# Pacing of the indirect row gathers issued from GpSimd, with a table of earlier completions per buffer

A Trainium2 kernel in raw Bass, reviewed for correctness before it was run.

## The reference

~~~python
import numpy as np
import jax
import jax.numpy as jnp
def _softmax(x, axis=-1):
    return jax.nn.softmax(x, axis=axis)
def _gelu(x):
    return jax.nn.gelu(x, approximate=True)
def _silu(x):
    return jax.nn.silu(x)
def _sigmoid(x):
    return jax.nn.sigmoid(x)
def _layernorm(x, axis=-1, eps=1e-05):
    m = jnp.mean(x, axis=axis, keepdims=True)
    v = jnp.var(x, axis=axis, keepdims=True)
    return (x - m) / jnp.sqrt(v + eps)
def _scatter_add(tgt, idx, src, axis=0):
    return tgt.at[idx].add(src)
def _segment_sum(src, seg, n):
    return jax.ops.segment_sum(src, seg, n)
kernel_name = 'mk_rec_standalone_d1_rec_r8_12985b'
def setup_inputs(seed: int=0):
    np.random.seed(seed)
    _w = jnp.asarray
    def _rec_inputs():
        import jax
        import jax.numpy as jnp
        _rk = jax.random.key(seed)
        r_ids = jax.random.randint(jax.random.fold_in(_rk, 1), (512, 32, 20), 0, 12500, jnp.int32)
        r_lengths = jax.random.randint(jax.random.fold_in(_rk, 2), (512, 32), 0, 21, jnp.int32)
        return (r_ids, r_lengths)
    r_ids, r_lengths = _rec_inputs()
    def _L0_rec_setup():
        import jax, jax.numpy as jnp
        import numpy as np
        B, F, V, L, E = (512, 32, 12500, 20, 64)
        key = jax.random.key(seed)
        k1, k2, k3 = jax.random.split(key, 3)
        ids = jax.random.randint(k1, (B, F, L), 0, V, dtype=jnp.int64)
        lengths = jax.random.randint(k2, (B, F), 0, L + 1, dtype=jnp.int64)
        tables = jax.random.normal(k3, (F, V, E), dtype=jnp.float32) * 0.02
        return {'ids': ids, 'lengths': lengths, 'tables': tables}
    _L0_rec_all = _L0_rec_setup()
    _L0_rec_in = {k: v for k, v in _L0_rec_all.items() if k in ('tables',)}
    del _L0_rec_all
    return {'r_ids': r_ids, 'r_lengths': r_lengths, 'L0_rec_tables': _L0_rec_in['tables']}
def reference(r_ids, r_lengths, L0_rec_tables):
    import jax
    import jax.numpy as jnp
    def _L0_rec_ref(ids, lengths, tables):
        import jax, jax.numpy as jnp
        import numpy as np
        B, F, V, L, E = (512, 32, 12500, 20, 64)
        F_, V_, E_ = tables.shape
        Bq, _, L_ = ids.shape
        flat = tables.reshape(F_ * V_, E_)
        offs = jnp.arange(F_, dtype=ids.dtype)[None, :, None] * V_
        emb = flat[ids + offs]
        mask = (jnp.arange(L_) < lengths[..., None]).astype(emb.dtype)
        pooled = jnp.einsum('bfle,bfl->bfe', emb, mask)
        out = pooled.reshape(Bq, F_ * E_)
        return jnp.nan_to_num(out)
    y = _L0_rec_ref(r_ids, r_lengths, L0_rec_tables)
    return y
_drawn_inputs = setup_inputs
def setup_inputs(seed=0):
    import zlib
    import numpy as np
    out = dict(_drawn_inputs(seed))
    spreads = {}
    factors = {}
    for name, (base, spread) in spreads.items():
        noise = np.random.default_rng([zlib.crc32(name.encode()), seed]).standard_normal(out[name].shape)
        drawn = base * np.exp(spread * noise) if base else spread * noise
        out[name] = jnp.asarray(drawn.astype(out[name].dtype))
    for name, factor in factors.items():
        out[name] = (out[name] * factor).astype(out[name].dtype)
    return out
~~~

## The kernel before

This version passed the check below.

~~~python
from contextlib import ExitStack
import concourse.bass as bass
from concourse import mybir
P = 128
M = 18
TRIO = 3
GROUP = 2 * TRIO
SETS = 2
PARTS = 3
CHUNKS = 7
PER_CHUNK = 6
PAIRS = PER_CHUNK // 2
AHEAD = 2
BUFFERS = 8
SLOTS = BUFFERS // 2
PUT_AT = 2
PARTED_AT = {0: 9, 1: 13, 2: 17, 3: 21, 4: 25, 5: 29}
PARTED_BY_VECTOR = {12: 6}
ADDS = (0, 5, 8, 13), (2, 6, 11)
FIRST_ADD = 2, 8
READ_FIRST, READ_SECOND, CLEAN = 1, CHUNKS + 1, CHUNKS + 3
SKIP = 1 << 22
DMA_SCRATCH = 15 * 1024
FMAX = 3.4028234663852886e38
MAGIC = 12582912.0
BYTE_UNIT = 2.0 ** -6
UPPER = 256.0
ALU = mybir.AluOpType
ACT = mybir.ActivationFunctionType
F32 = mybir.dt.float32
F16 = mybir.dt.float16
BF16 = mybir.dt.bfloat16
F8 = mybir.dt.float8e3
I16 = mybir.dt.int16
I32 = mybir.dt.int32
U8 = mybir.dt.uint8
AX_X = mybir.AxisListType.X
def geometry(B, V):
    J = -(-V // P)
    HALF = B // 2
    return J, HALF, 1 + CHUNKS * PER_CHUNK
def build_embedding_bag(nc, ids, lengths, tables, lookup_ids, lookup_lengths, lookup_place, ramps, triangle,
                        out_counted, out_gathered):
    B, F, L = ids.shape
    _, V, E = tables.shape
    J, HALF, GROUPS = geometry(B, V)
    G = F - M
    BLOCKS = B // P
    TILES = BLOCKS * G
    RANKS = TILES * P
    RECORD = L + 1
    WIDE = J * TRIO
    ROOM = -(-WIDE // 4) * 4
    JC = J // CHUNKS
    CE = JC * E
    HALVES = M * 2
    N = HALVES * GROUPS
    P_COLUMNS = GROUPS + 1
    LAST = GROUPS - 1
    EVICTIONS = 1 + CHUNKS * PAIRS
    LAST_BAGS = HALF - LAST * GROUP
    LAST_WORDS = LAST_BAGS // 2
    BODIES = TILES // BUFFERS
    STAGES = 2 * CHUNKS
    assert TILES % BUFFERS == 0 and BUFFERS % 2 == 0 and BODIES > 1
    assert J % CHUNKS == 0 and GROUPS * GROUP >= HALF and PER_CHUNK % 2 == 0 and CHUNKS * PER_CHUNK == LAST
    assert STAGES % AHEAD == 0 and P_COLUMNS % 2 == 0 and L < 32 and LAST_BAGS == 4 and 2 * EVICTIONS % SETS == 0
    assert TRIO * L <= 64 and WIDE <= 512 and HALF == 2 * P and 2 * PARTS * E <= 512
    assert (M - 1) * V + J * P <= F * V and F * V + SKIP < 1 << 24
    table_rows = tables.rearrange("f v e -> (f v) e")
    sorted_records = nc.dram_tensor("sorted_records", (RANKS, RECORD), I32, kind="Internal").ap()
    counted_bags = out_counted.rearrange("(h b) n -> h b n", h=2)
    counted_rows = counted_bags[:, 0:LAST * GROUP].rearrange("h (g x s) n -> g s h x n", x=2, s=TRIO)
    STORES = 2 * TRIO + LAST_WORDS
    added_at = {}
    for f in range(M):
        for stage in ADDS[f % 2]:
            if (f, stage) >= FIRST_ADD and len(added_at) < TILES:
                added_at[f, stage] = len(added_at)
    LEFT = len(added_at)
    with ExitStack() as ctx:
        def sb(name, shape, dt):
            return ctx.enter_context(nc.sbuf_tensor(name, shape, dt))
        def psum(name, shape, dt):
            return ctx.enter_context(nc.psum_tensor(name, shape, dt))
        def sem(name):
            return ctx.enter_context(nc.semaphore(name))
        count_words = [sb(f"counts{h}", [P, J * HALF // 4], I32) for h in range(2)]
        words = [w[:].bitcast(I16).rearrange("p (j w) -> p j w", w=HALF // 2) for w in count_words]
        counts = [w[:].bitcast(F8).rearrange("p (j w x) -> p j w x", w=HALF // 2, x=2) for w in count_words]
        table = sb("table", [P, PARTS, J * E], F32)
        onehot_p = sb("onehot_p", [P, AHEAD, PAIRS + 1, P, 2], BF16)
        onehot_j = sb("onehot_j", [P, AHEAD, PER_CHUNK + 1, ROOM], BF16)
        ramp = sb("ramp", [P, 2 * P + ROOM], F16)
        place = sb("place", [P, 2], F32)
        worth = sb("worth", [P, 2], F16)
        back_a_slot = sb("back_a_slot", [P, 1], F32)
        lane = sb("lane", [P, 1], I32)
        minus_eye = sb("minus_eye", [P, P], BF16)
        p_of = sb("p_of", [P, HALVES, P_COLUMNS], F16)
        j_of = sb("j_of", [P, N], F16)
        pooled = sb("pooled", [P, BLOCKS * E], F32)
        pooled_rows = pooled[:].rearrange("p (h x e) -> p h x e", h=2, x=2)
        row_now = sb("row_now", [P, BUFFERS, RECORD], I32)
        rows = sb("rows", [P, BUFFERS, L * E], F32)
        zeros = sb("zeros", [P, L * E], F32)
        records = sb("records", [P, TILES, RECORD], I32)
        gathered = sb("gathered", [P, BUFFERS * E], F32)
        place_now = sb("place_now", [P, BUFFERS], I32)
        rank = sb("rank", [P, TILES], I32)
        depth = sb("depth", [P, TILES], I32)
        arrival = sb("arrival", [P, TILES], I32)
        is_nan = sb("is_nan", [P, max(BLOCKS, SLOTS) * E], U8)
        FIRST_HALVES = slice(0, 2)
        OTHER_HALVES = slice(2, HALVES)
        def columns(halves):
            return slice(halves.start * GROUPS, halves.stop * GROUPS)
        lookups = rows[:].rearrange("p s n -> p (s n)")
        look_id, look_len = (lookups[:, k * N:(k + 1) * N].bitcast(I32) for k in range(2))
        work_a, work_b = (lookups[:, k * N:(k + 1) * N] for k in range(2, 4))
        scratch = count_words[1][:]
        at = [0]
        def piece(n, dt=I32):
            at[0] += n
            v = scratch[:, at[0] - n:at[0]]
            return v if dt == I32 else v.bitcast(dt)
        id_tile = piece(TILES * L).rearrange("p (k n) -> p k n", k=BLOCKS)
        len_tile = piece(TILES)
        first_row = piece(G * L).rearrange("p (f l) -> p f l", l=L)
        position = piece(G * L).rearrange("p (f l) -> p f l", l=L)
        masked = piece(G * L).rearrange("p (f l) -> p f l", l=L)
        value = piece(L + 1)
        last_rank = piece(TILES)
        length = piece(TILES, F32)
        has = piece((L + 1) * TILES, F32)
        until = piece((L + 1) * TILES, F32)
        before = piece(L + 1, F32)
        shift = piece(L + 1, F32)
        below = piece(L + 1, F32)
        rank_f, depth_f, arrival_f = piece(TILES, F32), piece(TILES, F32), piece(TILES, F32)
        halves = piece(P + L + 1).bitcast(F16)
        tri, has_sum, before_h = halves[:, 0:2 * P], halves[:, 2 * P:2 * P + L + 1], halves[:, 2 * P + L + 1:2 * (P + L + 1)]
        pairs = [psum(f"pairs{s}", [P, 2, 512], F32) for s in range(SETS)]
        rest = psum("rest", [P, 2, 512], F32)
        sums = [psum(f"sums{h}", [P, 512], F32) for h in range(2)]
        ramps_in = sem("ramps_in")
        first_lookups_in = sem("first_lookups_in")
        other_lookups_in = sem("other_lookups_in")
        lookups_read = sem("lookups_read")
        gather_ids_in = sem("gather_ids_in")
        triangle_in = sem("triangle_in")
        iotas_done = sem("iotas_done")
        prepared = sem("prepared")
        zeros_ready = sem("zeros_ready")
        table_in = [sem(f"table_in{c}") for c in range(CHUNKS)]
        rest_done = sem("rest_done")
        eye_ready = sem("eye_ready")
        rest_begun = sem("rest_begun")
        chunk_copied = sem("chunk_copied")
        rest_ready = sem("rest_ready")
        middle_ready = sem("middle_ready")
        low_ready = sem("low_ready")
        low_saved = sem("low_saved")
        parts_ready = sem("parts_ready")
        table_used = sem("table_used")
        onehots_ready = sem("onehots_ready")
        counted = sem("counted")
        counts_saved = sem("counts_saved")
        products_begun = sem("products_begun")
        sums_done = sem("sums_done")
        sums_read = sem("sums_read")
        pooled_scaled = sem("pooled_scaled")
        clean_step = sem("clean_step")
        pooled_ready = sem("pooled_ready")
        pooled_stored = sem("pooled_stored")
        lengths_in = sem("lengths_in")
        length_counts = sem("length_counts")
        ranked = sem("ranked")
        records_ready = sem("records_ready")
        records_out = sem("records_out")
        depths_ready = sem("depths_ready")
        buffer_ready = [sem(f"buffer_ready{k}") for k in range(BUFFERS)]
        rows_in = [sem(f"rows_in{k}") for k in range(BUFFERS)]
        fill_begun = sem("fill_begun")
        added = sem("added")
        gathered_ready = sem("gathered_ready")
        gathered_stored = [sem(f"gathered_stored{x}") for x in range(2)]
        def group(f, h, c, i):
            return f * (2 * GROUPS) + c * PER_CHUNK + (h * GROUPS + i + 1)
        def eviction(f, h, c, q):
            return f * (2 * EVICTIONS) + c * PAIRS + (h * EVICTIONS + q + 1)
        def eviction_at(stage, q):
            return eviction(stage // STAGES, stage // CHUNKS % 2, stage % CHUNKS, q)
        def slot(h, c, q):
            return (h * CHUNKS + c) * PAIRS + q
        by_vector = sorted(PARTED_BY_VECTOR.values())
        begun_in = {u: c for c, u in PARTED_AT.items()}
        PARTED = len(PARTED_AT)
        def parted(f, c):
            return f * PARTED + sorted(PARTED_AT).index(c) + 1
        def halves_of(c):
            return [slice(c * CE + x * CE // 2, c * CE + (x + 1) * CE // 2) for x in range(2)]
        def both_halves(part, c):
            return table[:, part, c * CE:(c + 1) * CE].rearrange("p (x n) -> p x n", x=2)
        def upper_halves(part):
            return table[:, part, :].bitcast(BF16).rearrange("p (n x) -> p n x", x=2)[:, :, 1]
        def lookup_group(c, i):
            return LAST if i < 0 else c * PER_CHUNK + i
        def onehot_set(h, c, i):
            return h % AHEAD if i < 0 else (h * CHUNKS + c) % AHEAD
        def buffer_p(i):
            return (0, 0) if i < 0 else (1 + i // 2, i % 2)
        def pair(h, c, q):
            return pairs[(h * EVICTIONS + c * PAIRS + q + 1) % SETS]
        def sorted_tile(t):
            return TILES - 1 - t // 2 if t % 2 == 0 else t // 2
        def column(t):
            return t % BUFFERS * BODIES + t // BUFFERS
        def known(n, below):
            return isinstance(n, int) and n < below
        block = ctx.enter_context(nc.Block())
        @block.sync
        def _(sp):
            first, other = columns(FIRST_HALVES), columns(OTHER_HALVES)
            sp.dma_start(place[:], lookup_place).then_inc(ramps_in, 16)
            sp.dma_start(look_id[:, first], lookup_ids[:, first]).then_inc(first_lookups_in, 16)
            sp.dma_start(look_len[:, first], lookup_lengths[:, first]).then_inc(first_lookups_in, 16)
            sp.dma_start(ramp[:, 0:2 * P + WIDE], ramps).then_inc(ramps_in, 16)
            def load(f, c):
                src = table_rows[f * V:f * V + J * P, :].rearrange("(p j) e -> p (j e)", j=J)
                sp.dma_start(table[:, 0, c * CE:(c + 1) * CE], src[:, c * CE:(c + 1) * CE]).then_inc(table_in[c], 16)
            def reload(f, c):
                if c < CHUNKS - 1:
                    sp.wait_ge(table_used, (f - 1) * (CHUNKS - 1) + c + 1)
                else:
                    sp.wait_ge(sums_done, 2 * f)
                load(f, c)
            def store(f):
                sp.wait_ge(pooled_ready, f + 1)
                for s in range(TRIO):
                    for h in range(2):
                        sp.dma_start(counted_rows[:, s, h, :, f * E:(f + 1) * E],
                                     pooled_rows[s:LAST * TRIO:TRIO, h]).then_inc(pooled_stored, 16)
                for w, there in enumerate((slice(LAST * GROUP, HALF, 3), slice(LAST * GROUP + 1, HALF - 1))):
                    sp.dma_start(counted_bags[:, there, f * E:(f + 1) * E],
                                 pooled_rows[LAST * TRIO + w:LAST * TRIO + w + 1]).then_inc(pooled_stored, 16)
            def fill_zeros(t):
                sp.dma_start(rows[:, t % BUFFERS, :], zeros[:]).then_inc(buffer_ready[t % BUFFERS], 16)
            def fill_records(t):
                s = sorted_tile(t)
                sp.dma_start(row_now[:, t % BUFFERS, :],
                             sorted_records[s * P:(s + 1) * P, :]).then_inc(buffer_ready[t % BUFFERS], 16)
            def refill(t):
                if t < TILES:
                    sp.wait_ge(added, t - BUFFERS + 1)
                    fill_zeros(t)
                    fill_records(t)
            for c in range(CHUNKS):
                load(0, c)
                if c == 2:
                    sp.dma_start(look_id[:, other], lookup_ids[:, other]).then_inc(other_lookups_in, 16)
                    sp.dma_start(look_len[:, other], lookup_lengths[:, other]).then_inc(other_lookups_in, 16)
            sp.wait_ge(zeros_ready, 1)
            sp.wait_ge(lookups_read, 1)
            for t in range(BUFFERS):
                fill_zeros(t)
            for f in range(1, M):
                for stage in range(STAGES):
                    if (f, stage) in added_at:
                        refill(added_at[f, stage] + BUFFERS)
                    if stage < CHUNKS:
                        reload(f, stage)
                    if (f, stage) == (1, CHUNKS):
                        sp.wait_ge(records_out, 16 * TILES)
                        for t in range(BUFFERS):
                            fill_records(t)
                    if stage == CLEAN + 1:
                        store(f - 1)
            for t in range(LEFT, TILES):
                refill(t + BUFFERS)
            store(M - 1)
            sp.wait_ge(pooled_stored, 16 * STORES * M)
        @block.gpsimd
        def _(pool):
            for out, pattern, base, by in (
                (value, [[1, L + 1]], 0, 0),
                (first_row, [[V, G], [0, L]], M * V, 0),
                (position, [[0, G], [1, L]], 0, 0),
                (records[:, :, L], [[P, TILES]], 0, 1),
                (lane[:], [[1, 1]], 0, 1),
            ) + tuple(
                (last_rank[:, column(k):column(k) + BODIES],
                 [[(sorted_tile(k + BUFFERS) - sorted_tile(k)) * P, BODIES]], sorted_tile(k) * P + P - 1, 0)
                for k in range(BUFFERS)
            ):
                nc.gpsimd.iota(out, pattern=pattern, base=base, channel_multiplier=by).then_inc(iotas_done, 1)
            last_row = pool.to_reg(F * V - 1)
            for k in range(BLOCKS):
                pool.wait_ge(records_ready, k + 1)
                for t in range(k * G, (k + 1) * G):
                    nc.gpsimd.indirect_dma_start(
                        out=sorted_records, out_offset=bass.IndirectOffsetOnAxis(ap=rank[:, t:t + 1], axis=0),
                        in_=records[:, t, :], in_offset=None).then_inc(records_out, 16)
            pool.wait_ge(depths_ready, 1)
            def gather(b, k):
                pool.wait_ge(buffer_ready[k], b * 32 + 32)
                pool.sem_inc(fill_begun, 1)
                n = pool.value_load(depth[0:1, bass.ds(b + column(k), 1)], min_val=1, max_val=L)
                with ExitStack() as deeper:
                    for l in range(L):
                        if l:
                            deeper.enter_context(pool.If(n > l))
                        nc.gpsimd.indirect_dma_start(
                            out=rows[:, k, l * E:(l + 1) * E], out_offset=None, in_=table_rows,
                            in_offset=bass.IndirectOffsetOnAxis(ap=row_now[:, k, l:l + 1], axis=0),
                            bounds_check=last_row, oob_is_err=False).then_inc(rows_in[k], 16)
            def put(b, x):
                pool.wait_ge(gathered_ready, b * 2 + (x + 1))
                pool.sem_inc(fill_begun, 1)
                for k in range(x * SLOTS, (x + 1) * SLOTS):
                    nc.gpsimd.indirect_dma_start(
                        out=out_gathered, out_offset=bass.IndirectOffsetOnAxis(ap=place_now[:, k:k + 1], axis=0),
                        in_=gathered[:, k * E:(k + 1) * E], in_offset=None).then_inc(gathered_stored[x], 16)
            def body(b, first):
                for k in range(BUFFERS):
                    if not first and k % SLOTS == PUT_AT:
                        put(b - 1, k // SLOTS)
                    gather(b, k)
            body(0, True)
            with pool.Fori(1, BODIES) as b:
                body(b, False)
            for x in range(2):
                put(BODIES - 1, x)
                pool.wait_ge(gathered_stored[x], 16 * SLOTS * BODIES)
        @block.scalar
        def _(act):
            act.dma_start(len_tile.rearrange("p (k f) -> p k f", k=BLOCKS),
                          lengths[:, M:F].rearrange("(k p) f -> p k f", p=P)).then_inc(lengths_in, 16)
            act.dma_start(tri, triangle).then_inc(triangle_in, 16)
            act.dma_start(id_tile, ids[:, M:F, :].rearrange("(k p) f l -> p k (f l)", p=P)).then_inc(gather_ids_in, 16)
            def save_counts(f, h, c, q):
                act.wait_ge(counted, eviction(f, h, c, q) + 1)
                if q < 0:
                    dst = words[h][:, :, LAST * TRIO:LAST * TRIO + LAST_WORDS]
                    src = pair(h, c, q)[:, 0, 0:WIDE].rearrange("p (j b) -> p j b", b=TRIO)[:, :, 0:LAST_WORDS]
                else:
                    g = lookup_group(c, 2 * q)
                    dst = words[h][:, :, g * TRIO:(g + 2) * TRIO].rearrange("p j (t b) -> p j t b", t=2)
                    src = pair(h, c, q)[:, :, 0:WIDE].rearrange("p t (j b) -> p j t b", b=TRIO)
                nc.scalar.activation(dst, src, ACT.Copy).then_inc(counts_saved, 1)
            def copy_chunk(f, c):
                if f == 0 and c == min(PARTED_AT):
                    act.wait_ge(rest_begun, 1)
                elif parted(f, c) > 1:
                    act.wait_ge(low_saved, parted(f, c) - 1)
                act.wait_ge(table_in[c], f * 16 + 16)
                nc.scalar.activation(rest[:, :, 0:CE // 2], both_halves(0, c), ACT.Copy).then_inc(chunk_copied, 1)
            def save_middle(f, c):
                act.wait_ge(rest_ready, parted(f, c))
                nc.scalar.activation(both_halves(1, c), rest[:, :, 0:CE // 2], ACT.Copy).then_inc(middle_ready, 1)
            def save_low(f, c):
                act.wait_ge(low_ready, parted(f, c))
                nc.scalar.activation(both_halves(2, c), rest[:, :, 0:CE // 2], ACT.Copy).then_inc(low_saved, 1)
            for f in range(M):
                for h in range(2):
                    save_counts(f, h, 0, -1)
                    for c in range(CHUNKS):
                        for q in range(PAIRS):
                            save_counts(f, h, c, q)
                            u = slot(h, c, q)
                            if u - 2 in begun_in:
                                save_low(f, begun_in[u - 2])
                            if u - 1 in begun_in:
                                save_middle(f, begun_in[u - 1])
                            if u in begun_in:
                                copy_chunk(f, begun_in[u])
        @block.tensor
        def _(pe):
            def count(f, h, c, q):
                n = eviction(f, h, c, q)
                free = n - (SETS - 2 if h == 0 and c == 0 and q < 1 else SETS - 1)
                if not known(free, 1):
                    pe.wait_ge(counts_saved, free)
                for x in range(1 if q < 0 else 2):
                    i = -1 if q < 0 else 2 * q + x
                    pe.wait_ge(onehots_ready, group(f, h, c, i) + 1)
                    s = onehot_set(h, c, i)
                    k, side = buffer_p(i)
                    last = nc.tensor.matmul(pair(h, c, q)[:, x, 0:WIDE], onehot_p[:, s, k, :, side],
                                            onehot_j[:, s, i + 1, 0:WIDE], start=True, stop=True)
                last.then_inc(counted, 1)
            parts = table[:].bitcast(BF16).rearrange("p t (j e x) -> p t j e x", e=E, x=2)
            def multiply(h, j0, j1):
                for j in range(j0, j1):
                    for k in range(HALF // P):
                        last = nc.tensor.matmul(sums[h][:, k * PARTS * E:(k + 1) * PARTS * E],
                                                counts[h][:, j, :, k], parts[:, :, j, :, 1],
                                                start=(j == 0 and k == 0), stop=(j == J - 1), skip_group_check=True)
                if j1 == J:
                    last.then_inc(sums_done, 1)
                elif h == 1 and j1 % JC == 0:
                    last.then_inc(table_used, 1)
            def begin_rest():
                pe.wait_ge(eye_ready, 1)
                pe.wait_ge(ramps_in, 32)
                for x in range(2):
                    last = nc.tensor.matmul(rest[:, x, :], minus_eye[:], ramp[:, 0:512], start=True, stop=True)
                last.then_inc(rest_begun, 1)
            def take_away(part, c, done):
                for x, half in enumerate(halves_of(c)):
                    last = nc.tensor.matmul(rest[:, x, 0:CE // 2], minus_eye[:], upper_halves(part)[:, half],
                                            start=False, stop=True, skip_group_check=True)
                last.then_inc(done, 1)
            def part_table(f, u):
                if u - 2 in begun_in:
                    pe.wait_ge(middle_ready, parted(f, begun_in[u - 2]))
                    take_away(1, begun_in[u - 2], low_ready)
                if u - 1 in begun_in:
                    pe.wait_ge(chunk_copied, parted(f, begun_in[u - 1]))
                    take_away(0, begun_in[u - 1], rest_ready)
            def phase(f, h, with_counts=True, with_products=True):
                if with_counts:
                    count(f, h, 0, -1)
                if with_products:
                    pe.wait_ge(counts_saved, eviction(f, h, 0, -1))
                    free = 2 * f + (h - 1)
                    if not known(free, 1):
                        pe.wait_ge(sums_read, free)
                    pe.sem_inc(products_begun, 1)
                for c in range(CHUNKS):
                    for q in range(PAIRS):
                        if with_counts:
                            count(f, h, c, q)
                        if with_products:
                            if h == 1 and q == 0:
                                if c in PARTED_AT:
                                    pe.wait_ge(low_saved, parted(f, c))
                                else:
                                    pe.wait_ge(parts_ready, f * (CHUNKS - PARTED) + by_vector.index(c) + 1)
                                pe.sem_inc(products_begun, 1)
                            multiply(1 - h, c * JC + q * JC // PAIRS, c * JC + (q + 1) * JC // PAIRS)
                        if with_counts:
                            part_table(f, slot(h, c, q))
            def rank_lengths():
                pe.wait_ge(triangle_in, 16)
                pe.wait_ge(length_counts, 1)
                nc.tensor.matmul(sums[0][:, 0:L + 1], tri[:, 0:P], has_sum, start=True, stop=False)
                nc.tensor.matmul(sums[0][:, 0:L + 1], tri[:, P:2 * P], before_h, start=False, stop=True)
                nc.tensor.matmul(sums[1][:, 0:L + 1], tri[:, P:2 * P], before_h, start=True, stop=True).then_inc(ranked, 1)
            rank_lengths()
            begin_rest()
            phase(0, 0, with_products=False)
            phase(0, 1)
            with pe.Fori(1, M) as f:
                for h in range(2):
                    phase(f, h)
            phase(M, 0, with_counts=False)
        @block.vector
        def _(dve):
            done = [0]
            def step(ins):
                done[0] += 1
                ins.then_inc(prepared, 1)
                dve.wait_ge(prepared, done[0])
            def rows_of_block(k):
                idx = records[:, k * G:(k + 1) * G, 0:L]
                lens = len_tile[:, k * G:(k + 1) * G].unsqueeze(2).to_broadcast([P, G, L])
                if k:
                    dve.wait_ge(records_ready, k)
                nc.vector.tensor_tensor(masked, position, lens, ALU.is_ge)
                step(nc.vector.tensor_tensor(idx, id_tile[:, k, :].rearrange("p (f l) -> p f l", l=L), first_row, ALU.add))
                nc.vector.scalar_tensor_tensor(out=idx, in0=masked, scalar=float(SKIP), in1=idx,
                                               op0=ALU.mult, op1=ALU.add).then_inc(records_ready, 1)
            def by_value(x):
                return x.rearrange("p (v t) -> p v t", t=TILES)
            def over_tiles(x):
                return x.unsqueeze(2).to_broadcast([P, L + 1, TILES])
            def count_lengths():
                step(nc.vector.tensor_scalar(length, len_tile, 0.0, float(L), ALU.max, ALU.min))
                step(nc.vector.tensor_tensor(by_value(has), length.unsqueeze(1).to_broadcast([P, L + 1, TILES]),
                                             over_tiles(value), ALU.is_equal))
                step(nc.vector.tensor_tensor_scan(until, has, has, 0.0, ALU.add, ALU.max))
                ends = by_value(until)[:, :, TILES - 1]
                nc.vector.memset(before[:, 0:1], 0.0)
                step(nc.vector.tensor_copy(before[:, 1:L + 1], ends[:, 0:L]))
                nc.vector.tensor_copy(before_h, before)
                nc.vector.tensor_tensor(has_sum, ends, before, ALU.subtract).then_inc(length_counts, 1)
            def rank_bags():
                dve.wait_ge(ranked, 1)
                step(nc.vector.scalar_tensor_tensor(out=shift, in0=sums[0][:, 0:L + 1], scalar=-1.0, in1=before,
                                                    op0=ALU.add, op1=ALU.subtract))
                nc.vector.tensor_copy(below, sums[1][:, 0:L + 1])
                step(nc.vector.tensor_tensor(by_value(until), by_value(until), over_tiles(shift), ALU.add))
                step(nc.vector.tensor_tensor(until, until, has, ALU.mult))
                step(nc.vector.tensor_reduce(out=rank_f, in_=until.rearrange("p (v t) -> p t v", t=TILES),
                                             axis=AX_X, op=ALU.add))
                nc.vector.tensor_copy(rank[:], rank_f)
            def find_depths():
                fits = has[:, 0:TILES * L].rearrange("p (t l) -> p t l", l=L)
                step(nc.vector.tensor_tensor(fits, below[:, 1:L + 1].unsqueeze(1).to_broadcast([P, TILES, L]),
                                             last_rank.unsqueeze(2).to_broadcast([P, TILES, L]), ALU.is_le))
                step(nc.vector.tensor_reduce(out=depth_f, in_=fits, axis=AX_X, op=ALU.add))
                step(nc.vector.tensor_scalar(depth_f, depth_f, 1.0, None, ALU.max))
                for k in range(BUFFERS):
                    mine = slice(column(k), column(k) + BODIES)
                    nc.vector.tensor_tensor_scan(arrival_f[:, mine], depth_f[:, mine], depth_f[:, mine], 0.0, ALU.add, ALU.max)
                step(nc.vector.tensor_copy(depth[:], depth_f))
                step(nc.vector.tensor_scalar(arrival[:], arrival_f, 16.0, None, ALU.mult))
                dve.sem_inc(depths_ready, 1)
            def columns_of_lookups(halves):
                part = columns(halves)
                a, b = work_a[:, part], work_b[:, part]
                step(nc.vector.tensor_scalar(a, look_id[:, part], 1.0 / J, 0.5 / J - 0.5, ALU.mult, ALU.add))
                step(nc.vector.tensor_scalar(b, a, MAGIC, MAGIC, ALU.add, ALU.subtract))
                nc.vector.tensor_copy(p_of[:, halves, 0:GROUPS], b.rearrange("p (h g) -> p h g", g=GROUPS))
                step(nc.vector.scalar_tensor_tensor(out=a, in0=b, scalar=-float(J), in1=look_id[:, part],
                                                    op0=ALU.mult, op1=ALU.add))
                step(nc.vector.tensor_scalar(b, a, float(TRIO), place[:, 1:2], ALU.mult, ALU.add))
                step(nc.vector.scalar_tensor_tensor(out=j_of[:, part], in0=look_len[:, part], scalar=place[:, 0:1], in1=b,
                                                    op0=ALU.is_gt, op1=ALU.mult))
                last = j_of[:, part].rearrange("p (h g) -> p h g", g=GROUPS)[:, :, LAST]
                step(nc.vector.tensor_scalar(last, last, back_a_slot[:], None, ALU.add))
            def weigh_lookups():
                moved = 2 * L - 0.5
                nc.vector.tensor_scalar(worth[:, 0:1], lane[:], 63.5, UPPER - 1, ALU.is_gt, ALU.mult)
                nc.vector.tensor_scalar(worth[:, 1:2], lane[:], moved, UPPER - 1, ALU.is_gt, ALU.mult)
                step(nc.vector.tensor_scalar(back_a_slot[:], lane[:], moved, None, ALU.is_gt))
                nc.vector.scalar_tensor_tensor(out=back_a_slot[:], in0=lane[:], scalar=63.5, in1=back_a_slot[:],
                                               op0=ALU.is_gt, op1=ALU.subtract)
                step(nc.vector.tensor_scalar(worth[:], worth[:], 1.0, None, ALU.add))
            def negate_eye():
                dve.wait_ge(ramps_in, 32)
                nc.vector.tensor_scalar(minus_eye[:], ramp_twice[:, :, 0], lane[:], -1.0, ALU.is_equal,
                                        ALU.mult).then_inc(eye_ready, 1)
            def prepare(c):
                if c == 0:
                    rank_bags()
                    dve.wait_ge(gather_ids_in, 16)
                if c < BLOCKS:
                    rows_of_block(c)
                elif c == BLOCKS:
                    find_depths()
                elif c == BLOCKS + 1:
                    dve.wait_ge(other_lookups_in, 32)
                    columns_of_lookups(OTHER_HALVES)
                    dve.sem_inc(lookups_read, 1)
            ramp_twice = ramp[:, 0:2 * P].rearrange("p (n x) -> p n x", x=2)
            def single(f, h):
                if f:
                    dve.wait_ge(counted, eviction(f - 1, h, 0, -1) + 1)
                n = (2 * f + h) * GROUPS + LAST
                s = onehot_set(h, 0, -1)
                nc.vector.tensor_scalar(onehot_p[:, s, 0, :, 0], ramp_twice[:, :, 0], p_of[:, 2 * f + h, LAST:LAST + 1], None,
                                        ALU.is_equal)
                nc.vector.tensor_scalar(onehot_j[:, s, 0, :], ramp[:, 2 * P:], j_of[:, n:n + 1], worth[:, 1:2],
                                        ALU.is_equal, ALU.mult).then_inc(onehots_ready, 1)
            def onehots(f, h, c, i):
                n = (2 * f + h) * GROUPS + lookup_group(c, i)
                s = onehot_set(h, c, i)
                if i % 2 == 0:
                    stage = f * STAGES + h * CHUNKS + c
                    if stage >= AHEAD:
                        dve.wait_ge(counted, eviction_at(stage - AHEAD, i // 2) + 1)
                    g = lookup_group(c, i)
                    nc.vector.tensor_tensor(onehot_p[:, s, 1 + i // 2, :, :], ramp_twice,
                                            p_of[:, 2 * f + h, g:g + 2].unsqueeze(1).to_broadcast([P, P, 2]), ALU.is_equal)
                nc.vector.tensor_scalar(onehot_j[:, s, i + 1, :], ramp[:, 2 * P:], j_of[:, n:n + 1], worth[:, 0:1],
                                        ALU.is_equal, ALU.mult).then_inc(onehots_ready, 1)
            cuts = [0]
            def cut_rest(f, c):
                sl = slice(c * CE, (c + 1) * CE)
                dve.wait_ge(table_in[c], f * 16 + 16)
                nc.vector.tensor_tensor(table[:, 1, sl], table[:, 0, sl], upper_halves(0)[:, sl],
                                        ALU.subtract).then_inc(rest_done, 1)
                cuts[0] += 1
            def cut_low(f, c):
                sl = slice(c * CE, (c + 1) * CE)
                dve.wait_ge(rest_done, cuts[0])
                nc.vector.tensor_tensor(table[:, 2, sl], table[:, 1, sl], upper_halves(1)[:, sl],
                                        ALU.subtract).then_inc(parts_ready, 1)
            cleaned = [0]
            def nan_to_num(x):
                w = x.shape[1]
                cleaned[0] += 2
                nc.vector.tensor_tensor(is_nan[:, 0:w], x, x, ALU.not_equal).then_inc(clean_step, 1)
                nc.vector.tensor_scalar(x, x, FMAX, -FMAX, ALU.min, ALU.max).then_inc(clean_step, 1)
                dve.wait_ge(clean_step, cleaned[0])
                return nc.vector.copy_predicated(x, is_nan[:, 0:w], zeros[:, 0:1].to_broadcast([P, w]))
            def read_sums(f, h):
                dve.wait_ge(sums_done, 2 * f + h + 1)
                if h == 0 and f:
                    dve.wait_ge(pooled_stored, f * 16 * STORES)
                nc.vector.tensor_reduce(
                    out=pooled[:, 2 * h * E:2 * (h + 1) * E].rearrange("p (k e) -> p k e", e=E),
                    in_=sums[h][:, 0:2 * PARTS * E].rearrange("p (k t e) -> p k e t", t=PARTS, e=E),
                    axis=AX_X, op=ALU.add).then_inc(sums_read, 1)
            def clean_pooled(f):
                dve.wait_ge(sums_read, 2 * f + 3)
                nc.vector.tensor_scalar(pooled[:], pooled[:], 1.0 / BYTE_UNIT, None, ALU.mult).then_inc(pooled_scaled, 1)
                dve.wait_ge(pooled_scaled, f + 1)
                nan_to_num(pooled[:]).then_inc(pooled_ready, 1)
            def add_rows(t):
                b, k = t // BUFFERS, t % BUFFERS
                if b and k % SLOTS == 0:
                    dve.wait_ge(gathered_stored[k // SLOTS], 16 * SLOTS * b)
                rows_then = dve.value_load(arrival[0:1, column(t):column(t) + 1], min_val=16, max_val=16 * L * BODIES)
                dve.wait_ge(rows_in[k], rows_then)
                nc.vector.tensor_reduce(out=gathered[:, k * E:(k + 1) * E],
                                        in_=rows[:, k, :].rearrange("p (l e) -> p e l", e=E),
                                        axis=AX_X, op=ALU.add)
                nc.vector.tensor_copy(place_now[:, k:k + 1], row_now[:, k, L:L + 1]).then_inc(added, 1)
                if (t + 1) % SLOTS == 0:
                    dve.wait_ge(added, t + 1)
                    x = k // SLOTS
                    nan_to_num(gathered[:, x * SLOTS * E:(x + 1) * SLOTS * E]).then_inc(gathered_ready, 1)
            def chunk(f, h, c):
                stage = h * CHUNKS + c
                if c == 0:
                    single(f, h)
                for i in range(PER_CHUNK):
                    onehots(f, h, c, i)
                    if stage in PARTED_BY_VECTOR and i == 1:
                        cut_rest(f, PARTED_BY_VECTOR[stage])
                    if stage in PARTED_BY_VECTOR and i == 4:
                        cut_low(f, PARTED_BY_VECTOR[stage])
                if f and stage == READ_FIRST:
                    read_sums(f - 1, 0)
                if f and stage == READ_SECOND:
                    read_sums(f - 1, 1)
                if f and stage == CLEAN:
                    clean_pooled(f - 1)
                if (f, stage) in added_at:
                    add_rows(added_at[f, stage])
            nc.vector.memset(ramp[:, 2 * P + WIDE:], 0.0)
            nc.vector.memset(zeros[:], 0.0).then_inc(zeros_ready, 1)
            dve.sem_inc(sums_read, 1)
            dve.wait_ge(iotas_done, 5 + BUFFERS)
            weigh_lookups()
            dve.wait_ge(lengths_in, 16)
            count_lengths()
            negate_eye()
            dve.wait_ge(first_lookups_in, 32)
            columns_of_lookups(FIRST_HALVES)
            for f in range(M):
                for h in range(2):
                    for c in range(CHUNKS):
                        chunk(f, h, c)
                        if f == 0 and h == 0:
                            prepare(c)
            for t in range(LEFT, TILES):
                add_rows(t)
            for h in range(2):
                read_sums(M - 1, h)
            clean_pooled(M - 1)
def kernel(r_ids, r_lengths, L0_rec_tables):
    import numpy as np
    import concourse.bacc as bacc
    from concourse.bass_utils import run_bass_kernel_spmd
    ids, lengths, tables = (np.ascontiguousarray(a) for a in (r_ids, r_lengths, L0_rec_tables))
    B, F, L = ids.shape
    _, V, E = tables.shape
    J, HALF, GROUPS = geometry(B, V)
    TILES = B // P * (F - M)
    def by_group(a):
        padded = np.zeros((2, GROUPS * GROUP, M, L), a.dtype)
        padded[:, :HALF] = a.reshape(2, HALF, M, L)
        there = np.zeros((2, 64, M, 2, GROUPS), a.dtype)
        there[:, :TRIO * L] = padded.reshape(2, GROUPS, 2, TRIO, M, L).transpose(2, 3, 5, 4, 0, 1).reshape(
            2, TRIO * L, M, 2, GROUPS)
        return there.reshape(P, M * 2 * GROUPS)
    place = np.zeros((2, 64, 2), np.float32)
    place[:, :, 0] = 1 << 20
    place[:, :TRIO * L, 0] = np.arange(TRIO * L) % L
    place[:, :TRIO * L, 1] = 1 + np.arange(TRIO * L) // L
    ramps = np.concatenate([np.arange(2 * P) // 2, 1 + np.arange(J * TRIO)]).astype(np.float16)
    arrays = {
        "ids": ids,
        "lengths": lengths,
        "tables": tables,
        "lookup_ids": by_group(ids[:, :M]),
        "lookup_lengths": by_group(np.broadcast_to(lengths[:, :M, None], (B, M, L))),
        "lookup_place": place.reshape(P, 2),
        "ramps": np.tile(ramps, (P, 1)),
        "triangle": np.concatenate([np.triu(np.ones((P, P)), 1), np.ones((P, P))], axis=1).astype(np.float16),
    }
    nc = bacc.Bacc("TRN2", target_bir_lowering=False, num_devices=1, dynamic_dma_scratch_size=DMA_SCRATCH)
    args = [nc.dram_tensor(n, a.shape, mybir.dt.from_np(a.dtype), kind="ExternalInput").ap()
            for n, a in arrays.items()]
    args.append(nc.dram_tensor("out_counted", (B, M * E), F32, kind="ExternalOutput").ap())
    args.append(nc.dram_tensor("out_gathered", (TILES * P, E), F32, kind="ExternalOutput").ap())
    build_embedding_bag(nc, *args)
    got = run_bass_kernel_spmd(nc, [arrays], core_ids=[0]).results[0]
    tiles = got["out_gathered"].reshape(B // P, F - M, P, E).transpose(0, 2, 1, 3).reshape(B, (F - M) * E)
    return np.concatenate([got["out_counted"], tiles], axis=1)
~~~

## The change

The change limits how many row gathers of one tile the GpSimd queue has outstanding at a time, so that a deep tile does not flood the DMA engines while the table loads of the counted half are streaming. Before gather `l` of a tile is issued, GpSimd waits until gather `l - UNDER_WAY` has been counted in `rows_in[k]`. The semaphore is never reset, so a new table `arrived` holds, for each tile, the count already reached by earlier tiles of the same buffer. It is the exclusive form of the running sum that `arrival` already holds.

~~~diff
--- before.py
+++ after.py
@@ -13,8 +13,9 @@
 AHEAD = 2
 BUFFERS = 8
 SLOTS = BUFFERS // 2
 PUT_AT = 2
+UNDER_WAY = 3
 PARTED_AT = {0: 9, 1: 13, 2: 17, 3: 21, 4: 25, 5: 29}
 PARTED_BY_VECTOR = {12: 6}
 ADDS = (0, 5, 8, 13), (2, 6, 11)
 FIRST_ADD = 2, 8
@@ -109,8 +110,9 @@
         place_now = sb("place_now", [P, BUFFERS], I32)
         rank = sb("rank", [P, TILES], I32)
         depth = sb("depth", [P, TILES], I32)
         arrival = sb("arrival", [P, TILES], I32)
+        arrived = sb("arrived", [P, TILES], I32)
         is_nan = sb("is_nan", [P, max(BLOCKS, SLOTS) * E], U8)
         FIRST_HALVES = slice(0, 2)
         OTHER_HALVES = slice(2, HALVES)
         def columns(halves):
@@ -136,9 +138,9 @@
         until = piece((L + 1) * TILES, F32)
         before = piece(L + 1, F32)
         shift = piece(L + 1, F32)
         below = piece(L + 1, F32)
-        rank_f, depth_f, arrival_f = piece(TILES, F32), piece(TILES, F32), piece(TILES, F32)
+        rank_f, depth_f, arrival_f, arrived_f = (piece(TILES, F32) for _ in range(4))
         halves = piece(P + L + 1).bitcast(F16)
         tri, has_sum, before_h = halves[:, 0:2 * P], halves[:, 2 * P:2 * P + L + 1], halves[:, 2 * P + L + 1:2 * (P + L + 1)]
         pairs = [psum(f"pairs{s}", [P, 2, 512], F32) for s in range(SETS)]
         rest = psum("rest", [P, 2, 512], F32)
@@ -305,12 +307,16 @@
             def gather(b, k):
                 pool.wait_ge(buffer_ready[k], b * 32 + 32)
                 pool.sem_inc(fill_begun, 1)
                 n = pool.value_load(depth[0:1, bass.ds(b + column(k), 1)], min_val=1, max_val=L)
+                before_tile = pool.value_load(arrived[0:1, bass.ds(b + column(k), 1)], min_val=0, max_val=16 * L * BODIES)
                 with ExitStack() as deeper:
                     for l in range(L):
                         if l:
                             deeper.enter_context(pool.If(n > l))
+                        if l >= UNDER_WAY:
+                            pool.wait_ge(rows_in[k], before_tile + 16 * (l - UNDER_WAY + 1))
+                            pool.sem_inc(fill_begun, 1)
                         nc.gpsimd.indirect_dma_start(
                             out=rows[:, k, l * E:(l + 1) * E], out_offset=None, in_=table_rows,
                             in_offset=bass.IndirectOffsetOnAxis(ap=row_now[:, k, l:l + 1], axis=0),
                             bounds_check=last_row, oob_is_err=False).then_inc(rows_in[k], 16)
@@ -504,8 +510,10 @@
                 for k in range(BUFFERS):
                     mine = slice(column(k), column(k) + BODIES)
                     nc.vector.tensor_tensor_scan(arrival_f[:, mine], depth_f[:, mine], depth_f[:, mine], 0.0, ALU.add, ALU.max)
                 step(nc.vector.tensor_copy(depth[:], depth_f))
+                step(nc.vector.tensor_tensor(arrived_f, arrival_f, depth_f, ALU.subtract))
+                step(nc.vector.tensor_scalar(arrived[:], arrived_f, 16.0, None, ALU.mult))
                 step(nc.vector.tensor_scalar(arrival[:], arrival_f, 16.0, None, ALU.mult))
                 dve.sem_inc(depths_ready, 1)
             def columns_of_lookups(halves):
                 part = columns(halves)
~~~

## The check

The check is the build for the chip, then a run in the instruction-level simulator with its race detector on. The run must end, and the outputs must be finite and agree with the reference within bounds. The ways it can end:

A. it passes
B. a data race: two accesses to the same memory (SBUF, PSUM or DRAM) that nothing orders, a PSUM bank conflict among them
C. a semaphore race: a wait that different increments can meet, or an increment or clear that is not ordered with a wait and can change what the wait sees
D. deadlock or hang: instructions wait on each other for ever, whether the build finds the cycle, the simulator stops, or the run times out
E. NaN or inf turns up in an output or on the way
F. wrong values: finite, but they differ from the reference by more than the check allows
G. a read of memory that was never written or still holds another tile's data, or an access out of bounds
H. the build refuses the kernel: no space, an operand or instruction that the hardware rules do not allow, or a check of the builder such as low-precision accumulation
I. the chip stops the program with an error

## The review, before the run

**The new wait on `rows_in[k]` (highest risk).** All writers of `rows_in[k]` are gathers that end in `.then_inc(rows_in[k], 16)`. Up to three of them are now outstanding when GpSimd executes `pool.wait_ge(rows_in[k], before_tile + 16 * (l - UNDER_WAY + 1))`.

Take `l = 3` in the first tile of a buffer, where `before_tile` is 0. Gathers 0, 1 and 2 have been issued with no wait between them, so 48 increments are pending and the wait asks for 16. Nothing makes those 16 belong to gather 0. Each gather's 16 comes from separate engines as they finish, so eight from gather 0, five from gather 1 and three from gather 2 also reach 16. The Trainium skill's page "DMA: Bandwidth & Descriptors" describes this case and asks for one semaphore per in-flight slot. It also says that DMAs on the same queue are not ordered in completion.

At `l = 4` the wait asks for 32 while gathers 1 to 3, and possibly part of gather 0, are outstanding. The same ambiguity repeats at every depth above 3. Tiles are sorted by length over 0..20, so most tiles reach it, the first one included.

**Contrast with the existing waits on DMA semaphores.** Each of these asks for the full total of everything issued on its semaphore:
- `first_lookups_in` is waited at 32 after two loads.
- `records_out` is waited at `16 * TILES`.
- `buffer_ready[k]` is waited at `b * 32 + 32`, and the next pair is issued only after `added`.
- `table_in[c]` has one load outstanding per chunk semaphore.
- `gathered_stored[x]` and `pooled_stored` are waited at complete rounds.
- VectorE's wait on `rows_in[k]` uses `arrival`, the inclusive total. The next tile's gathers cannot start before `added` and the refill.

The new wait is the only one at a partial total.

**Data consequences.** No data is read on the strength of the partial wait. `add_rows` still waits for the full `arrival`, and `rows[:, k, l*E:(l+1)*E]` is disjoint for each `l`. An early release only weakens the pacing, so wrong values or a plain data race are unlikely. What remains is whether the detector objects to the wait itself.

**Counts and progress.** For tile `b` of buffer `k`, `before_tile` is 16 times the depths of that buffer's earlier tiles. At gather `l`, exactly `before_tile + 16*l` has been issued, and the wait needs `16*2` less. It can always be met by DMAs already issued, so there is no hang. The wait sits inside the nested `If(n > l)`, so it runs only when the gather does.

**`arrived` values.** `arrival_f` is an inclusive scan restarted per buffer by `mine`, and subtracting the clamped `depth_f` gives the exclusive sum. The maximum is 16·20·6 = 1920, within `max_val` 2240. All values are small integers, exact in fp32.

**Ordering of `arrived`.** The scans precede `step(nc.vector.tensor_copy(depth[:], depth_f))`, whose wait also covers them. Both new instructions are wrapped in `step`, and `dve.sem_inc(depths_ready, 1)` comes later. GpSimd waits on `depths_ready` before its loads. This is safe.

**Scratch.** `count_words[1]` has 98·256/4 = 6272 words. The pieces now sum to 4937, so no slice is cut short. ScalarE first overwrites this area in half 1 of feature 0, after VectorE has passed `find_depths`. This is safe.

**SBUF.** The tensors sum to about 201,200 bytes per partition with the extra 224. With 15 KiB of DMA scratch out of 224 KiB, about 12 KB remain.

**Build.** A register-valued wait followed by `sem_inc` already exists for `buffer_ready`. A second `value_load` and the sum with a constant add little register pressure. `fill_begun` is never waited on, so its extra increments are harmless.

**Least trusted place:** the partial-count wait on `rows_in[k]` with three gathers sharing the semaphore. It would pass only if the detector treats gathers from one GpSimd queue as completing in order.

A 27%, B 3%, C 61%, D 3%, E 1%, F 1%, G 1%, H 2%, I 1%.

Forecast: C

## The result

The version failed with a semaphore race.

~~~text
SemaphoreRace: Pool (I-851) waits for semaphore $150 rows_in0 >= 16, which can be met by Pool (I-839) (incremented it to 16) and also by Pool (I-845) (incremented it to 48): on hardware the wait may pass after either.
~~~

## The repair

A later version passed the same check. Against the failing version:

~~~diff
--- before.py
+++ after.py
@@ -14,7 +14,8 @@
 BUFFERS = 8
 SLOTS = BUFFERS // 2
 PUT_AT = 2
-UNDER_WAY = 3
+def turn(l):
+    return (l + 1) // 2 % 2
 PARTED_AT = {0: 9, 1: 13, 2: 17, 3: 21, 4: 25, 5: 29}
 PARTED_BY_VECTOR = {12: 6}
 ADDS = (0, 5, 8, 13), (2, 6, 11)
@@ -66,7 +67,7 @@
     assert TILES % BUFFERS == 0 and BUFFERS % 2 == 0 and BODIES > 1
     assert J % CHUNKS == 0 and GROUPS * GROUP >= HALF and PER_CHUNK % 2 == 0 and CHUNKS * PER_CHUNK == LAST
     assert STAGES % AHEAD == 0 and P_COLUMNS % 2 == 0 and L < 32 and LAST_BAGS == 4 and 2 * EVICTIONS % SETS == 0
-    assert TRIO * L <= 64 and WIDE <= 512 and HALF == 2 * P and 2 * PARTS * E <= 512
+    assert L % 4 == 0 and TRIO * L <= 64 and WIDE <= 512 and HALF == 2 * P and 2 * PARTS * E <= 512
     assert (M - 1) * V + J * P <= F * V and F * V + SKIP < 1 << 24
     table_rows = tables.rearrange("f v e -> (f v) e")
     sorted_records = nc.dram_tensor("sorted_records", (RANKS, RECORD), I32, kind="Internal").ap()
@@ -110,8 +111,7 @@
         place_now = sb("place_now", [P, BUFFERS], I32)
         rank = sb("rank", [P, TILES], I32)
         depth = sb("depth", [P, TILES], I32)
-        arrival = sb("arrival", [P, TILES], I32)
-        arrived = sb("arrived", [P, TILES], I32)
+        arrived, arrival = (sb(name, [P, 2, TILES], I32) for name in ("arrived", "arrival"))
         is_nan = sb("is_nan", [P, max(BLOCKS, SLOTS) * E], U8)
         FIRST_HALVES = slice(0, 2)
         OTHER_HALVES = slice(2, HALVES)
@@ -139,7 +139,9 @@
         before = piece(L + 1, F32)
         shift = piece(L + 1, F32)
         below = piece(L + 1, F32)
-        rank_f, depth_f, arrival_f, arrived_f = (piece(TILES, F32) for _ in range(4))
+        rank_f, depth_f = piece(TILES, F32), piece(TILES, F32)
+        runs_f = until[:, 4 * TILES:(4 + L // 4) * TILES].rearrange("p (t q) -> p t q", t=TILES)
+        turn_f, arrival_f = (until[:, 2 * x * TILES:2 * (x + 1) * TILES].rearrange("p (x t) -> p x t", x=2) for x in range(2))
         halves = piece(P + L + 1).bitcast(F16)
         tri, has_sum, before_h = halves[:, 0:2 * P], halves[:, 2 * P:2 * P + L + 1], halves[:, 2 * P + L + 1:2 * (P + L + 1)]
         pairs = [psum(f"pairs{s}", [P, 2, 512], F32) for s in range(SETS)]
@@ -181,8 +183,9 @@
         records_ready = sem("records_ready")
         records_out = sem("records_out")
         depths_ready = sem("depths_ready")
+        scanned = sem("scanned")
         buffer_ready = [sem(f"buffer_ready{k}") for k in range(BUFFERS)]
-        rows_in = [sem(f"rows_in{k}") for k in range(BUFFERS)]
+        rows_in = [[sem(f"rows_in{k}_{x}") for x in range(2)] for k in range(BUFFERS)]
         fill_begun = sem("fill_begun")
         added = sem("added")
         gathered_ready = sem("gathered_ready")
@@ -307,19 +310,21 @@
             def gather(b, k):
                 pool.wait_ge(buffer_ready[k], b * 32 + 32)
                 pool.sem_inc(fill_begun, 1)
-                n = pool.value_load(depth[0:1, bass.ds(b + column(k), 1)], min_val=1, max_val=L)
-                before_tile = pool.value_load(arrived[0:1, bass.ds(b + column(k), 1)], min_val=0, max_val=16 * L * BODIES)
+                n = pool.value_load(depth[0:1, bass.ds(b + column(k), 1)], min_val=2, max_val=L)
+                landed = [pool.value_load(arrived[0:1, x, bass.ds(b + column(k), 1)], min_val=0, max_val=16 * L * BODIES)
+                          for x in range(2)]
                 with ExitStack() as deeper:
                     for l in range(L):
-                        if l:
+                        if l > 1:
                             deeper.enter_context(pool.If(n > l))
-                        if l >= UNDER_WAY:
-                            pool.wait_ge(rows_in[k], before_tile + 16 * (l - UNDER_WAY + 1))
+                        x = turn(l)
+                        if l % 2 and l > 1:
+                            pool.wait_ge(rows_in[k][x], landed[x] + 16 * sum(turn(i) == x for i in range(l)))
                             pool.sem_inc(fill_begun, 1)
                         nc.gpsimd.indirect_dma_start(
                             out=rows[:, k, l * E:(l + 1) * E], out_offset=None, in_=table_rows,
                             in_offset=bass.IndirectOffsetOnAxis(ap=row_now[:, k, l:l + 1], axis=0),
-                            bounds_check=last_row, oob_is_err=False).then_inc(rows_in[k], 16)
+                            bounds_check=last_row, oob_is_err=False).then_inc(rows_in[k][x], 16)
             def put(b, x):
                 pool.wait_ge(gathered_ready, b * 2 + (x + 1))
                 pool.sem_inc(fill_begun, 1)
@@ -506,13 +511,21 @@
                 step(nc.vector.tensor_tensor(fits, below[:, 1:L + 1].unsqueeze(1).to_broadcast([P, TILES, L]),
                                              last_rank.unsqueeze(2).to_broadcast([P, TILES, L]), ALU.is_le))
                 step(nc.vector.tensor_reduce(out=depth_f, in_=fits, axis=AX_X, op=ALU.add))
-                step(nc.vector.tensor_scalar(depth_f, depth_f, 1.0, None, ALU.max))
+                step(nc.vector.tensor_reduce(out=runs_f, in_=fits.rearrange("p t (q x) -> p t q x", x=4)[:, :, :, 1:3],
+                                             axis=AX_X, op=ALU.add))
+                step(nc.vector.tensor_reduce(out=turn_f[:, 1, :], in_=runs_f, axis=AX_X, op=ALU.add))
+                step(nc.vector.tensor_scalar(depth_f, depth_f, 2.0, None, ALU.max))
+                step(nc.vector.tensor_scalar(turn_f[:, 1, :], turn_f[:, 1, :], 1.0, None, ALU.max))
+                step(nc.vector.tensor_copy(depth[:], depth_f))
+                step(nc.vector.tensor_tensor(turn_f[:, 0, :], depth_f, turn_f[:, 1, :], ALU.subtract))
                 for k in range(BUFFERS):
                     mine = slice(column(k), column(k) + BODIES)
-                    nc.vector.tensor_tensor_scan(arrival_f[:, mine], depth_f[:, mine], depth_f[:, mine], 0.0, ALU.add, ALU.max)
-                step(nc.vector.tensor_copy(depth[:], depth_f))
-                step(nc.vector.tensor_tensor(arrived_f, arrival_f, depth_f, ALU.subtract))
-                step(nc.vector.tensor_scalar(arrived[:], arrived_f, 16.0, None, ALU.mult))
+                    for x in range(2):
+                        nc.vector.tensor_tensor_scan(arrival_f[:, x, mine], turn_f[:, x, mine], turn_f[:, x, mine], 0.0,
+                                                     ALU.add, ALU.max).then_inc(scanned, 1)
+                dve.wait_ge(scanned, 2 * BUFFERS)
+                step(nc.vector.tensor_tensor(turn_f, arrival_f, turn_f, ALU.subtract))
+                step(nc.vector.tensor_scalar(arrived[:], turn_f, 16.0, None, ALU.mult))
                 step(nc.vector.tensor_scalar(arrival[:], arrival_f, 16.0, None, ALU.mult))
                 dve.sem_inc(depths_ready, 1)
             def columns_of_lookups(halves):
@@ -611,8 +624,10 @@
                 b, k = t // BUFFERS, t % BUFFERS
                 if b and k % SLOTS == 0:
                     dve.wait_ge(gathered_stored[k // SLOTS], 16 * SLOTS * b)
-                rows_then = dve.value_load(arrival[0:1, column(t):column(t) + 1], min_val=16, max_val=16 * L * BODIES)
-                dve.wait_ge(rows_in[k], rows_then)
+                rows_then = [dve.value_load(arrival[0:1, x, column(t):column(t) + 1], min_val=16, max_val=16 * L * BODIES)
+                             for x in range(2)]
+                for x in range(2):
+                    dve.wait_ge(rows_in[k][x], rows_then[x])
                 nc.vector.tensor_reduce(out=gathered[:, k * E:(k + 1) * E],
                                         in_=rows[:, k, :].rearrange("p (l e) -> p e l", e=E),
                                         axis=AX_X, op=ALU.add)
~~~

## Which parts matter

Each of these was run through the same check:

- only the part of the repair at lines 69 to 114 (from `assert TRIO * L <= 64 and WIDE <= 512 and HALF == 2 * P and 2 * PARTS `) of the failing version: was refused by the build ("IndexError: For AP AP { tensor: Py(0x7fe50b98ade0), offset: Int(0), ap: BoxedI64Pairs([[112, 128], [56, 2], [1, 56]]), const_val: None, runtime_checks: RuntimeChecks(None), dep_tracking_offset: None }, index DynSlice(start=7, size=1, step=1), with start_max=7, for dimension 1 is out of range [0, 2). This range may be overly conservative - you can refine it with nc.s_assert_within/ge/le() /   line 284, in build_embedding_bag: @block.gpsimd /   line 334, in _: body(0, True)")
- the repair without its part at lines 69 to 114 (from `assert TRIO * L <= 64 and WIDE <= 512 and HALF == 2 * P and 2 * PARTS `) of the failing version: was refused by the build ("IndexError: too many indices for AP: access pattern is 2-dimensional, but 3 were indexed /   line 289, in build_embedding_bag: @block.gpsimd /   line 341, in _: body(0, True)")

## Why

**The fault.** Two lines in `gather(b, k)` cause it. Every gather of a tile ends in `.then_inc(rows_in[k], 16)`, all on one semaphore. The new wait `pool.wait_ge(rows_in[k], before_tile + 16 * (l - UNDER_WAY + 1))` asks for less than what has been issued there.

**Which wait the tool named.** The message gives `rows_in0 >= 16`, so `k = 0` and `before_tile + 16 * (l - 2) = 16`. The wait exists only for `l >= 3`, so its second term is at least 16, and `before_tile` must be 0. Depths are clamped to at least 1, so any later tile of that buffer has `before_tile >= 16` and waits for at least 32. I-851 is therefore the wait at `l = 3` in the first tile of buffer 0.

**Order of events.** Gathers 0, 1 and 2 of that tile are issued on `rows_in[0]` with no wait between them. They take it to 16, 32 and 48. The tool names I-839 for 16 and I-845 for 48, the first and third of these totals.

A DMA's 16 is a sum of single increments from engines that finish independently. Shares of gathers 0, 1 and 2 can add up to 16 before gather 0 is complete. The author's condition, that gather 0 has been counted, is not what the wait tests. Deeper `l` repeats the pattern: 16·l has been issued on top of `before_tile`, and the wait asks for 32 less.

**What the repair does.** `turn(l)` gives 0, 1, 1, 0, 0, 1, 1, 0, … and `rows_in[k]` becomes a pair of semaphores. The wait moves to odd `l > 1` and asks for `landed[x] + 16 * sum(turn(i) == x for i in range(l))`.
- At `l = 3`, `x` is 0 and only gather 0 was issued there, so the wait is for 16.
- At `l = 5`, `x` is 1 and gathers 1 and 2 were issued there, so the wait is for 32.
- At `l = 7`, `x` is 0 and gathers 0, 3 and 4 were issued there, so the wait is for 48.

Each wait now asks for everything issued so far on its semaphore, and the DMAs still in flight count on the other one. This cures the ambiguity rather than hiding it. Up to four gathers can now be under way instead of the three aimed at, for example 1 to 4 before the wait at `l = 5`.

**Supporting lines.**
- `arrived` and `arrival` gain a dimension of 2, because there are two running totals.
- `runs_f` counts the `l` with `l % 4` in {1, 2}, which are turn 1. That is why `L % 4 == 0` is asserted.
- The clamps to 2 and 1 and `if l > 1` give each semaphore at least one gather per tile.
- VectorE waits on both totals before it reads `rows`.
- `scanned` orders the scans before the subtraction, now that the copy into `depth` precedes them.

Taking the new scratch from `until` instead of separate pieces changes where it lies and does not touch the race.

**What the partial runs show.** Both were refused by the build. With the [P, 2, TILES] tables alone, the old two-index load fails. Without them, the three-index load has too many indices. They show that these edits go together. Neither reached the simulator, so no run isolates the lines that end the race.

**Not settled.** Whether the clamp to depth 2 is needed for the check was not run apart. No run shows whether the pacing helps the time.

## On a chip

The wait would be unreliable on a chip too: the Trainium skill's page "DMA: Bandwidth & Descriptors" says that two DMAs in flight on one semaphore can fill each other's count. By the code the outputs would survive, because `add_rows` still waits for the full `arrival` and each `l` writes its own columns of `rows`. What is lost is the knowledge of which gathers have landed, and with it a firm limit of three under way; at most 32 increments are still missing when a paced gather is issued.

## The review in hindsight

The review was right, and one step decided it: "Gathers 0, 1 and 2 have been issued with no wait between them, so 48 increments are pending and the wait asks for 16." The tool's message carries the same two numbers, a wait for 16 and a total of 48, and names the semaphore of buffer 0.

The comparison with the other DMA waits, all of which ask for a full total, marked the new line as the exception. Keeping data safety apart from the validity of the wait kept the review from forecasting wrong values or a plain data race.

It left one question open, whether the detector treats gathers from one GpSimd queue as completing in order. The result answers it: the detector does not. No real flaw in the argument shows.

## What to carry to other kernels

When a change adds a wait on a DMA semaphore, write down how much can have been issued on that semaphore, from any queue, by the time the wait passes. If the wait asks for less, increments of later DMAs that were issued with no wait for the earlier ones between them can meet it, even when all of them come from one queue. To pace DMAs in flight, give the groups separate semaphores so that each wait asks for the whole total of its own, as the repair does with two. Then check that every other waiter on the old semaphore now waits on all the new ones.
